# A change to a kernel

A Trainium2 kernel in raw Bass. Each change is traced through the code before it is run; then its result is given, and at the end why.

## The inputs

The reference program's inputs, by name, type and shape:

~~~text
L0_attn_x: float32 [1, 1024, 256]
L0_attn_norm_w: float32 [256]
L0_attn_wq: float32 [2048, 256]
L0_attn_wk: float32 [2048, 256]
L0_attn_wv: float32 [2048, 256]
L0_attn_wo: float32 [256, 2048]
L0_attn_qA: float32 [16, 256]
L0_attn_qB: float32 [2048, 16]
L0_attn_kA: float32 [16, 256]
L0_attn_kB: float32 [2048, 16]
L0_attn_vA: float32 [16, 256]
L0_attn_vB: float32 [2048, 16]
L0_attn_oA: float32 [16, 2048]
L0_attn_oB: float32 [256, 16]
L0_ffn_gate_w: float32 [8, 256]
L0_ffn_w1: float32 [8, 256, 176]
L0_ffn_w3: float32 [8, 256, 176]
L0_ffn_w2: float32 [8, 176, 256]
L0_ffn_sw1: float32 [256, 352]
L0_ffn_sw3: float32 [256, 352]
L0_ffn_sw2: float32 [352, 256]
L0_c: float32 [1, 256]
L0_wmod: float32 [256, 1536]
~~~

## The kernel

This version passes the check below. Parts that the changes do not touch are left out, as marked.

~~~python
import concourse.bass as bass
from concourse import mybir
from contextlib import ExitStack
T = 1024
D = 256
KD = D // 128
H = 16
DH = 128
WIN = 64
R = 16
PAIRS = H // 2
PW = 3 * 2 * DH
NB = T // 128
E = 8
FI = 176
CH = 14
SHARED = 3
GK = 2 * E + 1
UPW = 5 * 128
SCALE = DH ** -0.5
LORA_SCALE = 1.0 / R
LN_EPS = 1e-5
RMS_EPS = 1e-6
PE_STEP = [("S", 0), ("Q", 0), ("S", 1), ("Q", 1), ("T", 0), ("V", 0), ("G", 0), ("O", 0),
           ("S", 2), ("Q", 2), ("T", 1), ("X", 0), ("P", 0), ("V", 1), ("Q", 3), ("O", 1),
           ("S", 3), ("G", 1), ("Q", 4), ("T", 2), ("X", 1), ("V", 2), ("O", 2), ("Q", 5),
           ("W", 0), ("T", 3), ("G", 2), ("W", 1), ("X", 2), ("Q", 6), ("O", 3), ("Q", 7),
           ("X", 3), ("V", 3), ("W", 2), ("W", 3)]
ACT_STEP = [("E", 0), ("Q", 0), ("E", 1), ("Q", 1), ("T", 0), ("V", 0), ("O", 0), ("E", 2),
            ("Q", 2), ("GH", 0), ("T", 1), ("X", 0), ("V", 1), ("Q", 3), ("O", 1), ("E", 3),
            ("Q", 4), ("T", 2), ("X", 1), ("PH", 0), ("GH", 1), ("V", 2), ("O", 2), ("Q", 5),
            ("T", 3), ("X", 2), ("Q", 6), ("GH", 2), ("O", 3), ("Q", 7), ("X", 3), ("V", 3),
            ("GR", 0)]
DVE_STEP = [("M", 0), ("QA", 0), ("M", 1), ("QA", 1), ("N", 0), ("G", 0), ("QR", 0), ("M", 2),
            ("QA", 2), ("XL", 0), ("N", 1), ("P", 0), ("QR", 1), ("QA", 3), ("M", 3), ("G", 1),
            ("QR", 2), ("QA", 4), ("N", 2), ("XL", 1), ("W", 0), ("QR", 3), ("QA", 5), ("N", 3),
            ("G", 2), ("W", 1), ("XL", 2), ("QR", 4), ("QA", 6), ("QR", 5), ("QA", 7), ("XL", 3),
            ("W", 2), ("QR", 6), ("QR", 7), ("W", 3), ("GT", 0)]
POOL_STEP = [("QB", 0), ("QB", 1), ("GL", 0), ("QB", 2), ("PG", 0), ("QB", 3), ("PL", 0),
             ("QB", 4), ("GL", 1), ("QB", 5), ("QB", 6), ("GL", 2), ("QB", 7)]
PE_LAST = [("S", 0), ("S", 1), ("T", 0), ("S", 2), ("O", 0), ("S", 3), ("T", 1), ("X", 0),
           ("O", 1), ("T", 2), ("X", 1), ("O", 2), ("W", 0), ("T", 3), ("W", 1), ("X", 2),
           ("O", 3), ("X", 3), ("W", 2), ("W", 3), ("Z", 0), ("Z", 1)]
ACT_LAST = [("E", 0), ("E", 1), ("T", 0), ("E", 2), ("O", 0), ("T", 1), ("E", 3), ("X", 0),
            ("O", 1), ("T", 2), ("X", 1), ("O", 2), ("T", 3), ("X", 2), ("O", 3), ("X", 3),
            ("U", 0), ("ZR", 0), ("U", 1), ("ZH", 0), ("ZH", 1)]
DVE_LAST = [("M", 0), ("M", 1), ("N", 0), ("M", 2), ("N", 1), ("M", 3), ("XL", 0), ("N", 2),
            ("XL", 1), ("N", 3), ("W", 0), ("W", 1), ("XL", 2), ("XL", 3), ("W", 2), ("W", 3),
            ("ZN", 0), ("ZL", 0), ("ZL", 1)]
FILL_KINDS = "QVGP"
FILL_AT = {e: j for j, e in enumerate(e for e in PE_STEP if e[0] in FILL_KINDS)}
FILL_AT_6 = {e: j for j, e in enumerate(e for e in FILL_AT if e[0] != "G")}
QS_AHEAD = [0, 2, 4, 6, 1, 3, 5, 7]
AHEAD = ([("G", m) for m in range(3)]
         + [("Q", 0), ("Q", 2), ("V", 0), ("Q", 4), ("Q", 6), ("V", 1), ("Q", 1), ("Q", 3), ("V", 2),
            ("Q", 5), ("Q", 7), ("V", 3), ("P", 0), ("G1", 0), ("G1", 1), ("G1", 2)])
FILLS_AHEAD = len(AHEAD)
FILLS = len(FILL_AT)
def build(nc, x, cos_t, sin_t, mask, ident, c_col, w_mod, norm_w, w_qkv, w_o, lora_pairs, lora_all,
          gate_w, w_up, w_down, tie, out):
    f32, f32r, bf16 = mybir.dt.float32, mybir.dt.float32r, mybir.dt.bfloat16
    ALU, ACT, AX = mybir.AluOpType, mybir.ActivationFunctionType, mybir.AxisListType
    ctx = ExitStack()
    with ctx:
        def sb(name, shape, dt=f32):
            return ctx.enter_context(nc.sbuf_tensor(name, shape, dt))
        def sem(name):
            return ctx.enter_context(nc.semaphore(name))
        x_sb = sb("x_sb", [128, NB, D])
        res = sb("res", [128, NB, D])
        hi_t = sb("hi_t", [128, KD, T], f32r)
        lo_t = sb("lo_t", [128, KD, T], f32r)
        cos_sb = sb("cos_sb", [128, T])
        sin_sb = sb("sin_sb", [128, T])
        mask_sb = sb("mask_sb", [128, 2, 512], bf16)
        id_sb = sb("id_sb", [128, 128])
        id_bf = sb("id_bf", [128, 128], bf16)
        w_raw = sb("w_raw", [128, 2, KD, PW])
        w_hi = sb("w_hi", [128, 2, KD, PW], f32r)
        w_lo = sb("w_lo", [128, 2, KD, PW], f32r)
        lora_raw = sb("lora_raw", [96, 4 * D])
        lora_p = sb("lora_p", [96, 4 * D], f32r)
        lora_c = sb("lora_c", [96, 4 * D], f32r)
        wo_raw = sb("wo_raw", [128, 2, 2, D])
        wo_hi = sb("wo_hi", [128, 2, 2, D], f32r)
        wo_lo = sb("wo_lo", [128, 2, 2, D], f32r)
        q_t = sb("q_t", [128, 2, 2, T])
        k_t = sb("k_t", [128, 2, 2, WIN + T])
        v_sb = sb("v_sb", [128, 2, NB, 2 * DH])
        v_off = sb("v_off", [128, 2, NB, 2 * DH])
        qk_raw = sb("qk_raw", [128, 4, 512])
        rot_a = sb("rot_a", [128, 2, 512])
        rot_b = sb("rot_b", [128, 2, 512])
        probs = sb("probs", [128, 2, 512])
        probs_t = sb("probs_t", [128, 2, 512])
        o_norm = sb("o_norm", [128, 2, 512])
        o_hi = sb("o_hi", [128, 2, 512], f32r)
        o_lo = sb("o_lo", [128, 2, 512], f32r)
        neg_max = sb("neg_max", [128, 2, 4])
        row_sum = sb("row_sum", [128, 2, 4])
        row_inv = sb("row_inv", [128, 2, 4])
        mod_b = sb("mod_b", [128, 2, D])
        mod_c = sb("mod_c", [128, 2, KD])
        small = sb("small", [128, 488])
        gate_t = w_hi[0:GK, :, 1, 0:512]
        g_hi = w_hi[:, 0, 1, 512:512 + NB * E]
# ... lines 107 to 139 left out
        bank = [ctx.enter_context(nc.psum_tensor(f"bank{i}", [128, 512], f32)) for i in range(8)]
        S_BANK, PT_BANK, O_BANK, OT_BANK, W_BANK = bank[0:2], bank[2], bank[3], bank[4], bank[5]
        FILL_BANK = bank[6:8]
        LG_BANK = bank[0]
# ... lines 144 to 166 left out
        o_ready, o_kept, o_turned = sem("o_ready"), sem("o_kept"), sem("o_turned")
        oh_kept, ol_kept, w_ready, w_added = (
            sem("oh_kept"), sem("ol_kept"), sem("w_ready"), sem("w_added"))
# ... lines 170 to 189 left out
        def steps(eng, order, last_order, step):
            with eng.Fori(0, PAIRS // 2 - 1) as i:
                for slot in range(2):
                    step(i * 2 + slot, slot, i, order, FILL_AT)
            step(PAIRS - 2, 0, PAIRS // 2 - 1, [e for e in order if e[0][0] != "G"], FILL_AT_6)
            step(PAIRS - 1, 1, PAIRS // 2 - 1, last_order, {})
        def fill(p, j):
            at = FILLS_AHEAD + j
            bank_no = p * (FILLS // 2)
            return (FILL_BANK[at % 2][:, :], fill_kept[at % 2], bank_no + (at // 2 + 1),
                    bank_no + (at // 2 + 2), p * FILLS + (at + 1))
        def ahead(kind, n):
            return fill(0, AHEAD.index((kind, n)) - FILLS_AHEAD)
        def per_column(rows, row, n):
            return rows[:, row:row + 1, :].broadcast_to([128, n, D])
        def lo_of_weights(eng, count, slot, m):
            eng.wait_ge(w_hi_done, count)
            cols = slice(m * 256, m * 256 + 256)
            eng.tensor_tensor(out=w_lo[:, slot, :, cols], in0=w_raw[:, slot, :, cols],
                               in1=w_hi[:, slot, :, cols].bitcast(f32), op=ALU.subtract) \
                .then_inc(w_lo_done, 1)
            eng.wait_ge(w_lo_done, count)
        def gate_wo(eng, count, of, slot):
            eng.wait_ge(of[1], of[3])
            eng.tensor_tensor(out=wo_raw[:, slot], in0=wo_raw[:, slot],
                               in1=mod_b[:, 0:1].broadcast_to([128, 2, D]), op=ALU.mult) \
                .then_inc(wo_gated, 1)
            eng.wait_ge(wo_gated, count)
        def place(t, slot):
            head, cols = t // 2 % 2, (t % 2) * 512
            if t < 4:
                return q_t[:, slot, head, cols:cols + 512]
            return k_t[:, slot, head, WIN + cols:WIN + cols + 512]
        def raw_up(s):
            return w_raw[:, s % 2, s // 2, 0:UPW]
        def raw_down(s):
            return wo_raw[:, s % 2, s // 2]
# ... lines 227 to 230 left out
            def load_pair(p, slot):
                sp.dma_start(w_raw[:, slot], w_qkv[bass.ds(p, 1)].rearrange("o p k n -> (o p) k n")) \
                    .then_inc(ld_raw[slot], 16)
            def load_wo(p, slot):
                sp.dma_start(wo_raw[:, slot], w_o[bass.ds(p, 1)].rearrange("o p h n -> (o p) h n")) \
                    .then_inc(ld_wo[slot], 16)
            def load_lora(n):
                sp.dma_start(lora_raw[:, :], lora_pairs[bass.ds(n, 1)].rearrange("o r n -> (o r) n")) \
                    .then_inc(ld_lora, 16)
            def move_values(slot):
                sp.dma_start(v_off[0:64, slot, 1:NB], v_sb[64:128, slot, 0:NB - 1]) \
                    .then_inc(v_moved[slot], 16)
                sp.dma_start(v_off[64:128, slot, :], v_sb[0:64, slot, :]).then_inc(v_moved[slot], 16)
# ... lines 244 to 278 left out
            def load_up(c, s):
                sp.dma_start(raw_up(s), w_up[bass.ds(c, 1)].rearrange("o p n -> (o p) n")) \
                    .then_inc(ld_up[s], 16)
            def load_down(c, s):
                sp.dma_start(raw_down(s), w_down[bass.ds(c, 1)].rearrange("o p n -> (o p) n")) \
                    .then_inc(ld_down[s], 16)
# ... lines 285 to 289 left out
            def next_chunk(n, c, s):
                sp.wait_ge(up_w_lo, n - 3)
                load_up(c, s)
                sp.wait_ge(down_w_lo, n - 3)
                load_down(c, s)
# ... lines 295 to 308 left out
        def _(pool):
            pool.memset(k_t[:, :, :, 0:WIN], 0.0).then_inc(zeroed, 1)
            pool.wait_ge(zeroed, 1)
            def lo_of_wo(count, slot):
                pool.wait_ge(wo_hi_done, count)
                pool.tensor_tensor(out=wo_lo[:, slot], in0=wo_raw[:, slot],
                                   in1=wo_hi[:, slot].bitcast(f32), op=ALU.subtract) \
                    .then_inc(wo_lo_done, 1)
                pool.wait_ge(wo_lo_done, count)
            def rotate_b(count, half_count, of, free, i, cols):
                pool.wait_ge(of[1], of[3])
                pool.wait_ge(rotated, free)
                pool.tensor_tensor(out=rot_b[0:64, i % 2], in0=qk_raw[64:128, i % 4],
                                   in1=sin_sb[64:128, cols], op=ALU.mult).then_inc(rot_b_half, 1)
                pool.wait_ge(rot_b_half, half_count)
                pool.tensor_tensor(out=rot_b[64:128, i % 2], in0=qk_raw[0:64, i % 4],
                                   in1=sin_sb[0:64, cols], op=ALU.mult).then_inc(rot_b_done, 1)
                pool.wait_ge(rot_b_done, count)
            pool.wait_ge(lora_hi, 1)
# ... lines 328 to 348 left out
            for i, t in enumerate(QS_AHEAD):
                of, cols = ahead("Q", t), slice((t % 2) * 512, (t % 2) * 512 + 512)
                if i % 2:
                    rotate_b(i + 1, (i + 1) // 2, of, i + 3, i, cols)
                else:
                    pool.wait_ge(q_swap_done, i // 2 + 1)
                    pool.wait_ge(rotated, i + 3)
                    pool.tensor_tensor(out=rot_b[:, 0], in0=q_swapped[:, i // 2 % 2],
                                       in1=sin_swapped[:, cols], op=ALU.mult).then_inc(rot_b_done, 1)
                    pool.wait_ge(rot_b_done, i + 1)
            lo_of_wo(1, 0)
# ... lines 360 to 363 left out
            def step(p, slot, half, order, at):
                for kind, n in order:
                    if kind == "QB":
                        rotate_b(p * 8 + (9 + n), p * 8 + (5 + n), fill(p, at["Q", n]),
                                 p * 8 + (11 + n), n, slice((n % 2) * 512, (n % 2) * 512 + 512))
                    if kind == "GL":
                        lo_of_weights(pool, p * 3 + (7 + n), slot, n)
                    if kind == "PG":
                        gate_wo(pool, p + 2, fill(p, at["P", 0]), 1 - slot)
                    if kind == "PL":
                        lo_of_wo(p + 2, 1 - slot)
# ... lines 375 to 378 left out
            def lo_of_up(count, s):
                pool.wait_ge(up_w_hi, count)
                pool.tensor_tensor(out=w_lo[:, s % 2, 0, 0:UPW], in0=raw_up(s),
                                   in1=w_hi[:, s % 2, 0, 0:UPW].bitcast(f32), op=ALU.subtract) \
                    .then_inc(up_w_lo, 1)
                pool.wait_ge(up_w_lo, count)
            def lo_of_down(count, s):
                pool.wait_ge(down_w_hi, count)
                pool.tensor_tensor(out=wo_lo[:, s % 2, 0], in0=raw_down(s),
                                   in1=wo_hi[:, s % 2, 0].bitcast(f32), op=ALU.subtract) \
                    .then_inc(down_w_lo, 1)
                pool.wait_ge(down_w_lo, count)
# ... lines 391 to 402 left out
        def _(act):
# ... lines 404 to 410 left out
            def split_lora_hi(n, used):
                act.wait_ge(ld_lora, n * 16 + 16)
                if used is not None:
                    act.wait_ge(filled, used)
                act.activation(lora_p[:, :], lora_raw[:, :], ACT.Copy).then_inc(lora_hi, 1)
# ... lines 416 to 430 left out
            for half in range(2):
                act.wait_ge((h_done, h_done_1)[half], 1)
                at = slice(4 * half, 4 * half + 4)
                for b in range(4 * half, 4 * half + 4):
                    act.activation(sq_out[:, b], res[:, b], ACT.Square,
# ... lines 436 to 438 left out
            def keep(of, dst, scale):
                act.wait_ge(filled, of[4])
                act.activation(dst, of[0], ACT.Copy, scale=scale).then_inc(of[1], 1)
            def keep_projection(of, t, free):
                act.wait_ge(rotated, free)
                keep(of, qk_raw[:, t % 4], SCALE if t < 4 else 1.0)
            def swap(of, i):
                act.wait_ge(of[1], of[3])
                if i >= 4:
                    act.wait_ge(rot_b_done, i - 3)
                act.activation(q_swapped[0:64, i // 2 % 2], qk_raw[64:128, i % 4], ACT.Copy)
                act.activation(q_swapped[64:128, i // 2 % 2], qk_raw[0:64, i % 4], ACT.Copy) \
                    .then_inc(q_swap_done, 1)
            def keep_values(of, v, slot):
                keep(of, v_sb[:, slot, 2 * v:2 * v + 2].rearrange("p b d -> p (b d)"), 1.0)
            def hi_of_weights(of, slot, m):
                act.wait_ge(of[1], of[3])
                cols = slice(m * 256, m * 256 + 256)
                act.activation(w_hi[:, slot, :, cols], w_raw[:, slot, :, cols], ACT.Copy) \
                    .then_inc(w_hi_done, 1)
            def hi_of_wo(count, slot):
                act.wait_ge(wo_gated, count)
                act.activation(wo_hi[:, slot], wo_raw[:, slot], ACT.Copy).then_inc(wo_hi_done, 1)
            for m in range(3):
                hi_of_weights(ahead("G", m), 0, m)
            act.wait_ge(ld_small, 48)
            for n in range(4):
                k, half = n % 2, n // 2
                act.wait_ge(h_turned, n + 1)
                act.activation(hi_t[:, k, half * 512:half * 512 + 512], bank[2 + n][:, :],
                               ACT.Identity, scale=nw_sb[:, k:k + 1]).then_inc(h_hi, 1)
            split_lora_hi(1, 3)
            act.wait_ge(ld_id, 16)
            act.activation(id_bf[:, :], id_sb[:, :], ACT.Copy).then_inc(id_done, 1)
            act.wait_ge(squared, NB)
            for kind, n in AHEAD[3:]:
                if kind == "Q":
                    i = QS_AHEAD.index(n)
                    act.wait_ge(rotated, i + 1)
                    keep(ahead(kind, n), qk_raw[:, i % 4], SCALE if n < 4 else 1.0)
                    if i % 2 == 0:
                        swap(ahead(kind, n), i)
                if kind == "V":
                    keep_values(ahead(kind, n), n, 0)
            for m in range(3):
                hi_of_weights(ahead("G1", m), 1, m)
            hi_of_wo(1, 0)
            split_lora_hi(2, FILLS_AHEAD)
            def root_after(half):
                act.wait_ge(var_done, 2 + half)
                at = slice(4 * half, 4 * half + 4)
                act.activation(rstd[:, at], tmp8[:, at], ACT.Sqrt).then_inc(std_done, 1)
            def keep_z(n):
                k, half = n % 2, n // 2
                cols = slice(half * 512, half * 512 + 512)
                act.wait_ge(z_turned, n + 1)
                act.activation(h2_t[:, k, cols], FILL_BANK[k][:, :], ACT.Identity,
                               bias=mod_c[:, 0, k:k + 1], scale=mod_c[:, 1, k:k + 1]) \
                    .then_inc(z_kept, 1)
                act.activation(hi_t[:, k, cols], FILL_BANK[k][:, :], ACT.Identity,
                               bias=mod_c[:, 0, k:k + 1], scale=mod_c[:, 1, k:k + 1]) \
                    .then_inc(z_hi, 1)
            def hi_of_up(count, s):
                act.wait_ge(ld_up[s], count)
                act.activation(w_hi[:, s % 2, 0, 0:UPW], raw_up(s), ACT.Copy).then_inc(up_w_hi, 1)
            def step(p, slot, half, order, at):
                act.activation(small[:, 84:85], id_sb[:, 0:1], ACT.Exp)
                if at:
                    act.wait_ge(scored, p * 4 + 1)
                for kind, n in order:
                    unit = p * 4 + n
                    if kind == "Q":
                        keep_projection(fill(p, at[kind, n]), n, p * 8 + (9 + n))
                    if kind == "V":
                        keep_values(fill(p, at[kind, n]), n, 1 - slot)
                    if kind == "PH":
                        hi_of_wo(p + 2, 1 - slot)
                    if kind == "GH":
                        hi_of_weights(fill(p, at["G", n]), slot, n)
                    if kind == "GR":
                        last_one = max(j for e, j in at.items() if e[0] in "GP")
                        split_lora_hi(p + 3, fill(p, last_one)[4])
                    if kind == "E":
                        act.wait_ge(maxed, unit + 1)
                        for b in range(4):
                            last = act.activation(probs[:, n % 2, b * 128:b * 128 + 128],
                                                  S_BANK[n % 2][:, b * 128:b * 128 + 128], ACT.Exp,
                                                  bias=neg_max[:, n % 2, b:b + 1],
                                                  accum_out=row_sum[:, n % 2, b:b + 1])
                        last.then_inc(exped, 1)
                    if kind == "T":
                        act.wait_ge(p_turned, unit + 1)
                        act.activation(probs_t[:, n % 2], PT_BANK[:, :], ACT.Copy).then_inc(p_kept, 1)
                    if kind == "O":
                        act.wait_ge(o_ready, unit + 1)
                        act.wait_ge(summed, unit + 1)
                        for b in range(4):
                            last = act.activation(o_norm[:, n % 2, b * 128:b * 128 + 128],
                                                  O_BANK[:, b * 128:b * 128 + 128], ACT.Identity,
                                                  scale=row_inv[:, n % 2, b:b + 1])
                        last.then_inc(o_kept, 1)
                    if kind == "X":
                        act.wait_ge(o_turned, unit + 1)
                        act.activation(o_hi[:, n % 2], OT_BANK[:, :], ACT.Copy).then_inc(oh_kept, 1)
                    if kind == "U":
                        hi_of_up(16, n)
                    if kind == "ZR":
                        root_after(n)
                    if kind == "ZH":
                        keep_z(n)
            steps(act, ACT_STEP, ACT_LAST, step)
            def hi_of_down(count, s):
                act.wait_ge(ld_down[s], count)
                act.activation(wo_hi[:, s % 2, 0], raw_down(s), ACT.Copy).then_inc(down_w_hi, 1)
            def silu(c, slot):
                act.wait_ge(up_ready, c + 1)
                act.activation(qk_raw[:, slot], bank[2 + slot][:, :], ACT.Silu) \
                    .then_inc(silu_done, 1)
            def hi(c, slot):
                act.wait_ge(act_done, c + 1)
                act.activation(o_hi[:, slot], probs[:, slot], ACT.Copy).then_inc(act_hi, 1)
            root_after(1)
            for c in range(2):
                silu(c, c)
                hi_of_up(16, 2 + c)
            for n in range(2, 4):
                keep_z(n)
            for c in range(2):
                hi(c, c)
                hi_of_down(16, c)
            act.wait_ge(lg_done, 1)
            act.activation(sc, lg, ACT.Exp).then_inc(lg_exp, 1)
            silu(2, 0)
            hi_of_up(32, 0)
            act.wait_ge(gates_done, 1)
            act.activation(g_hi, t64, ACT.Copy).then_inc(g_hi_done, 1)
            for n in range(2):
                act.wait_ge(g_turned, n + 1)
                act.activation(gate_t[:, n], FILL_BANK[n][0:GK, :], ACT.Copy) \
                    .then_inc(gates_kept, 1)
            act.wait_ge(down_done, 1)
            hi(2, 0)
            hi_of_down(16, 2)
            def chunk(c, s, up_count, down_count):
                silu(c, s % 2)
                if up_count is not None:
                    hi_of_up(up_count, (s + 2) % 4)
                act.wait_ge(act_done, c + 1)
                act.wait_ge(down_done, c - 1)
                hi(c, s % 2)
                hi_of_down(down_count, s)
            chunk(3, 3, 32, 16)
            with act.Fori(1, CH // 2 - 1) as i:
                for s in range(4):
                    chunk(i * 4 + s, s, i * 16 + (16 + 16 * ((s + 2) // 4)), i * 16 + 16)
            for s in range(4):
                chunk(2 * CH - 4 + s, s, 16 * CH // 2 if s < 2 else None, 16 * CH // 2)
        @block.vector
        def _(dve):
            dve.sem_inc(ol_kept, 1)
            dve.sem_inc(w_added, 1)
            dve.sem_inc(rotated, 4)
            def mean_and_variance(source, blocks, base):
                for b in blocks:
                    dve.bn_stats(stats[:, b], source[:, b]).then_inc(stats_done, 1)
                dve.wait_ge(stats_done, base + len(blocks))
                for b in blocks:
                    dve.bn_aggr(mean_var[:, b], stats[:, b]).then_inc(stats_done, 1)
                dve.wait_ge(stats_done, base + 2 * len(blocks))
                at = slice(blocks[0], blocks[-1] + 1)
                dve.tensor_scalar(out=tmp8[:, at], in0=mean_var[:, at, 1], scalar1=LN_EPS,
                                  scalar2=None, op0=ALU.add).then_inc(var_done, 1)
            def invert(at, count):
                dve.wait_ge(std_done, count)
                dve.reciprocal(rstd[:, at], rstd[:, at]).then_inc(rstd_done, 1)
                dve.wait_ge(rstd_done, count)
            def normalise(dst, source, blocks, done):
                for b in blocks:
                    dve.tensor_scalar(out=dst[:, b], in0=source[:, b],
                                      scalar1=mean_var[:, b, 0:1], scalar2=rstd[:, b:b + 1],
                                      op0=ALU.subtract, op1=ALU.mult).then_inc(done, 1)
            dve.wait_ge(silu_c, 1)
            dve.tensor_copy(c_rep, sil_c.rearrange("p (k o) -> p k o", o=1)
                            .broadcast_to([128, KD, 128])).then_inc(c_spread, 1)
            dve.wait_ge(ld_x, 16)
            mean_and_variance(x_sb, range(NB), 0)
            def split_lora_lo(n):
                dve.wait_ge(lora_hi, n + 1)
                dve.tensor_tensor(out=lora_p[32:64], in0=lora_raw[32:64],
                                  in1=lora_p[32:64].bitcast(f32), op=ALU.subtract) \
                    .then_inc(lora_lo, 1)
            invert(slice(0, NB), 1)
            dve.scalar_tensor_tensor(out=shift, in0=mean_var[:, :, 0], scalar=-1.0, in1=rstd,
                                     op0=ALU.mult, op1=ALU.mult).then_inc(shifted, 1)
# ... lines 633 to 640 left out
            def fold(of, loaded, slot, m):
                dve.wait_ge(ld_raw[slot], loaded)
                dve.wait_ge(filled, of[4])
                view = w_raw[:, slot, :, m * 256:m * 256 + 256]
                dve.scalar_tensor_tensor(out=view, in0=of[0].rearrange("p (k n) -> p k n", k=KD),
                                         scalar=LORA_SCALE, in1=view, op0=ALU.mult, op1=ALU.add) \
                    .then_inc(of[1], 1)
            def fold_wo(of, loaded, slot):
                dve.wait_ge(ld_wo[slot], loaded)
                dve.wait_ge(filled, of[4])
                view = wo_raw[:, slot]
                dve.scalar_tensor_tensor(out=view, in0=of[0].rearrange("p (h n) -> p h n", h=2),
                                         scalar=LORA_SCALE, in1=view, op0=ALU.mult, op1=ALU.add) \
                    .then_inc(of[1], 1)
            def rotate_a(of, free, i, t):
                dve.wait_ge(of[1], of[3])
                dve.wait_ge(rotated, free)
                dve.tensor_tensor(out=rot_a[:, i % 2], in0=qk_raw[:, i % 4],
                                  in1=cos_sb[:, (t % 2) * 512:(t % 2) * 512 + 512], op=ALU.mult) \
                    .then_inc(rot_a_done, 1)
            def rotate(count, i, t, slot):
                dve.wait_ge(rot_a_done, count)
                dve.wait_ge(rot_b_done, count)
                dve.tensor_tensor(out=place(t, slot), in0=rot_a[:, i % 2], in1=rot_b[:, i % 2],
                                  op=ALU.add).then_inc(rotated, 1)
            for m in range(3):
                fold(ahead("G", m), 16, 0, m)
            for half in range(2):
                at = slice(4 * half, 4 * half + 4)
                dve.wait_ge(squared, 4 * half + 4)
                dve.tensor_scalar(out=tmp8[:, at], in0=ssq[:, at], scalar1=1.0 / D, scalar2=RMS_EPS,
                                  op0=ALU.mult, op1=ALU.add).then_inc(ms_done, 1)
                dve.wait_ge(rms_done, 1 + half)
                dve.reciprocal(rms[:, at], rms[:, at]).then_inc(ms_done, 1)
                dve.wait_ge(ms_done, 2 * half + 2)
                for b in range(4 * half, 4 * half + 4):
                    dve.tensor_scalar(out=h_norm[:, b], in0=res[:, b], scalar1=rms[:, b:b + 1],
                                      scalar2=None, op0=ALU.mult).then_inc(h_normed, 1)
            def lo_of_h(n):
                k, half = n % 2, n // 2
                cols = slice(half * 512, half * 512 + 512)
                dve.wait_ge(h_hi, n + 1)
                dve.scalar_tensor_tensor(out=lo_t[:, k, cols], in0=bank[2 + n][:, :],
                                         scalar=nw_sb[:, k:k + 1],
                                         in1=hi_t[:, k, cols].bitcast(f32), op0=ALU.mult,
                                         op1=ALU.subtract).then_inc(h_lo, 1)
            for n in range(4):
                lo_of_h(n)
            split_lora_lo(1)
            dve.wait_ge(mod_ready, 3)
            dve.tensor_copy(mod_c[:, 0], bank[0][:, 0:KD])
            dve.tensor_scalar(out=mod_c[:, 1], in0=bank[0][:, KD:2 * KD], scalar1=1.0, scalar2=None,
                              op0=ALU.add).then_inc(cols_kept, 1)
            gates = mod_b[:, :].rearrange("p a d -> p (a d)")
            dve.tensor_scalar(out=sgn_g, in0=bank[1][:, :], scalar1=0.0, scalar2=2.0,
                              op0=ALU.is_ge, op1=ALU.mult).then_inc(mod_kept, 1)
            dve.wait_ge(mod_kept, 1)
            dve.scalar_tensor_tensor(out=gates, in0=sgn_g, scalar=-1.0, in1=bank[1][:, :],
                                     op0=ALU.add, op1=ALU.mult).then_inc(mod_kept, 1)
            dve.wait_ge(mod_kept, 2)
            dve.tensor_scalar(out=gates, in0=gates, scalar1=0.25, scalar2=None,
                              op0=ALU.max).then_inc(mod_kept, 1)
            dve.wait_ge(mod_kept, 3)
            dve.scalar_tensor_tensor(out=gates, in0=sgn_g, scalar=-1.0, in1=gates, op0=ALU.add,
                                     op1=ALU.mult).then_inc(mod_kept, 1)
            dve.wait_ge(mod_kept, 4)
            dve.wait_ge(ld_tab, 64)
            for i, t in enumerate(QS_AHEAD):
                if i >= 2:
                    rotate(i - 1, i - 2, QS_AHEAD[i - 2], 0)
                rotate_a(ahead("Q", t), i + 3, i, t)
                view = res[:, 4 * (i // 2 % 2):4 * (i // 2 % 2) + 4]
                if i in (0, 2):
                    dve.tensor_tensor(out=view, in0=view, in1=per_column(mod_b, 0, 4),
                                      op=ALU.mult).then_inc(res_done, 1)
                if i in (1, 3):
                    dve.wait_ge(res_done, i)
                    dve.tensor_tensor(out=view, in0=view, in1=x_sb[:, 4 * (i // 2):4 * (i // 2) + 4],
                                      op=ALU.add).then_inc(res_done, 1)
            rotate(7, 6, QS_AHEAD[6], 0)
            fold_wo(ahead("P", 0), 16, 0)
            fold(ahead("G1", 0), 16, 1, 0)
            rotate(8, 7, QS_AHEAD[7], 0)
            fold(ahead("G1", 1), 16, 1, 1)
            fold(ahead("G1", 2), 16, 1, 2)
            gate_wo(dve, 1, ahead("P", 0), 0)
            for m in range(3):
                lo_of_weights(dve, m + 4, 1, m)
            dve.wait_ge(res_done, 4)
            def normal_after(half):
                blocks = range(4 * half, 4 * half + 4)
                dve.wait_ge(w_added, 4 * PAIRS - 1 + 2 * half)
                mean_and_variance(res, blocks, 2 * NB + 8 * half)
                invert(slice(4 * half, 4 * half + 4), 2 + half)
                normalise(z_sb, res, blocks, z_done)
            def lo_of_z(n):
                k, half = n % 2, n // 2
                cols = slice(half * 512, half * 512 + 512)
                dve.wait_ge(z_hi, n + 1)
                dve.tensor_tensor(out=lo_t[:, k, cols], in0=h2_t[:, k, cols],
                                  in1=hi_t[:, k, cols].bitcast(f32), op=ALU.subtract) \
                    .then_inc(z_lo, 1)
            def step(p, slot, half, order, at):
                if at:
                    dve.wait_ge(scored, p * 4 + 1)
                for kind, n in order:
                    unit = p * 4 + n
                    if kind == "M":
                        dve.wait_ge(scored, unit + 1)
                        dve.tensor_reduce(out=neg_max[:, n % 2],
                                          in_=S_BANK[n % 2][:, :].rearrange("p (b k) -> p b k", b=4),
                                          axis=AX.X, op=ALU.max, negate=True).then_inc(maxed, 1)
                    if kind == "N":
                        dve.wait_ge(exped, unit + 3)
                        dve.reciprocal(row_inv[:, n % 2], row_sum[:, n % 2]).then_inc(summed, 1)
                    if kind == "XL":
                        dve.wait_ge(oh_kept, unit + 1)
                        dve.tensor_tensor(out=o_lo[:, n % 2], in0=OT_BANK[:, :],
                                          in1=o_hi[:, n % 2].bitcast(f32), op=ALU.subtract) \
                            .then_inc(ol_kept, 1)
                    if kind == "W":
                        dve.wait_ge(w_ready, unit + 1)
                        dve.wait_ge(w_added, unit + 1)
                        view = res[:, 2 * n:2 * n + 2].rearrange("p b d -> p (b d)")
                        dve.tensor_tensor(out=view, in0=W_BANK[:, :], in1=view, op=ALU.add) \
                            .then_inc(w_added, 1)
                    if kind == "QA":
                        rotate_a(fill(p, at["Q", n]), p * 8 + (11 + n), n, n)
                    if kind == "QR":
                        rotate(p * 8 + (9 + n), n, n, 1 - slot)
                    if kind == "P":
                        fold_wo(fill(p, at["P", 0]), half * 16 + (16 + 16 * slot), 1 - slot)
                    if kind == "G":
                        fold(fill(p, at["G", n]), half * 16 + 32, slot, n)
                    if kind == "GT":
                        split_lora_lo(p + 3)
                    if kind == "ZN":
                        normal_after(n)
                    if kind == "ZL":
                        lo_of_z(n)
            steps(dve, DVE_STEP, DVE_LAST, step)
            normal_after(1)
            def multiply(c, slot):
                dve.wait_ge(silu_done, c + 1)
                if isinstance(c, int) and c < SHARED:
                    dve.tensor_tensor(out=probs[:, slot], in0=qk_raw[:, slot],
                                      in1=bank[4 + slot][:, :], op=ALU.mult).then_inc(act_done, 1)
                else:
                    dve.tensor_tensor(out=rot_a[:, slot], in0=qk_raw[:, slot],
                                      in1=bank[4 + slot][:, :], op=ALU.mult).then_inc(mul_done, 1)
                    dve.wait_ge(mul_done, c + (1 - SHARED))
                    dve.tensor_tensor(out=probs[:, slot], in0=rot_a[:, slot],
                                      in1=bank[6 + slot][:, :], op=ALU.mult).then_inc(act_done, 1)
            def lo(c, slot):
                dve.wait_ge(act_hi, c + 1)
                dve.tensor_tensor(out=o_lo[:, slot], in0=probs[:, slot],
                                  in1=o_hi[:, slot].bitcast(f32), op=ALU.subtract) \
                    .then_inc(act_lo, 1)
            for c in range(2):
                multiply(c, c)
            for c in range(2):
                lo(c, c)
            def by_block(view):
                return view.rearrange("p (b e) -> p b e", e=E)
            def spread(view):
                return view.rearrange("p (b o) -> p b o", o=1).broadcast_to([128, NB, E])
            done = [0]
            def then_wait(ins):
                done[0] += 1
                ins.then_inc(gating, 1)
                dve.wait_ge(gating, done[0])
            dve.wait_ge(logits, 1)
            then_wait(dve.tensor_reduce(out=m8, in_=by_block(LG_BANK[:, 0:NB * E]), axis=AX.X,
                                        op=ALU.max))
            dve.tensor_tensor(out=by_block(lg), in0=by_block(LG_BANK[:, 0:NB * E]), in1=spread(m8),
                              op=ALU.subtract).then_inc(lg_done, 1)
            dve.wait_ge(lg_exp, 1)
            then_wait(dve.tensor_reduce(out=m8, in_=by_block(sc), axis=AX.X, op=ALU.add))
            then_wait(dve.reciprocal(m8, m8))
            then_wait(dve.tensor_tensor(out=by_block(sc), in0=by_block(sc), in1=spread(m8),
                                        op=ALU.mult))
            for left, one_hot in ((sc, oh1), (lg, oh2)):
                then_wait(dve.tensor_reduce(out=m8, in_=by_block(left), axis=AX.X, op=ALU.max))
                then_wait(dve.tensor_tensor(out=by_block(t64), in0=by_block(left), in1=spread(m8),
                                            op=ALU.is_equal))
                then_wait(dve.tensor_tensor(out=t64, in0=t64, in1=tie_sb, op=ALU.mult))
                then_wait(dve.tensor_reduce(out=m8, in_=by_block(t64), axis=AX.X, op=ALU.max))
                then_wait(dve.tensor_tensor(out=by_block(one_hot), in0=by_block(t64),
                                            in1=spread(m8), op=ALU.is_equal))
                if left is sc:
                    then_wait(dve.scalar_tensor_tensor(out=lg, in0=oh1, scalar=-2.0, in1=sc,
                                                       op0=ALU.mult, op1=ALU.add))
            then_wait(dve.tensor_tensor(out=oh1, in0=oh1, in1=oh2, op=ALU.add))
            then_wait(dve.tensor_tensor(out=sc, in0=sc, in1=oh1, op=ALU.mult))
            then_wait(dve.tensor_reduce(out=m8, in_=by_block(sc), axis=AX.X, op=ALU.add))
            then_wait(dve.reciprocal(m8, m8))
            dve.tensor_tensor(out=by_block(t64), in0=by_block(sc), in1=spread(m8), op=ALU.mult) \
                .then_inc(gates_done, 1)
            dve.wait_ge(g_hi_done, 1)
# ... lines 840 to 846 left out
            def chunk(c, slot):
                multiply(c, slot)
                lo(c, slot)
            def output(half):
                dve.wait_ge(down_done, CH * (half + 1))
                for j in range(2):
                    b = 4 * half + 2 * j
                    dve.tensor_tensor(out=y_out[:, b:b + 2],
                                      in0=bank[j][:, :].rearrange("p (b d) -> p b d", b=2),
                                      in1=per_column(mod_b, 1, 2), op=ALU.mult).then_inc(y_scaled, 1)
                for j in range(2):
                    b = 4 * half + 2 * j
                    dve.wait_ge(y_scaled, 2 * half + 1 + j)
                    dve.tensor_tensor(out=y_out[:, b:b + 2], in0=y_out[:, b:b + 2],
                                      in1=res[:, b:b + 2], op=ALU.add).then_inc(y_done, 1)
# ... lines 862 to 872 left out
        def _(pe):
            def three(dst, lhs, rhs, contraction, **more):
                n = 0
                for at in contraction:
                    for a, b in ((0, 0), (0, 1), (1, 0)):
                        n += 1
                        last = pe.matmul(dst, lhs(a, at), rhs(b, at), start=n == 1,
                                         stop=n == 3 * len(contraction), **more)
                return last
            t_parts, w_parts, wo_parts, o_parts = (
                (hi_t, lo_t), (w_hi, w_lo), (wo_hi, wo_lo), (o_hi, o_lo))
            def modulation(dst, col, n):
                for k in range(KD):
                    last = pe.matmul(dst, c_rep[:, k], wm_sb[:, k, col:col + n], start=k == 0,
                                     stop=k == KD - 1)
                return last
            def lora(of, loaded, m):
                pe.wait_ge(lora_lo, loaded)
                pe.wait_ge(of[1], of[2])
                for k in range(KD):
                    last = pe.matmul(of[0][:, k * 256:k * 256 + 256],
                                     lora_c[:, m * 256 + k * 128:m * 256 + k * 128 + 128],
                                     lora_p[:, m * 256:m * 256 + 256], start=True, stop=True)
                last.then_inc(filled, 1)
            def lora_wo(of, loaded):
                pe.wait_ge(lora_lo, loaded)
                pe.wait_ge(of[1], of[2])
                for h in range(2):
                    last = pe.matmul(of[0][:, h * 256:h * 256 + 256],
                                     lora_p[:, 768 + h * 128:768 + h * 128 + 128],
                                     lora_c[:, 768:1024], start=True, stop=True)
                last.then_inc(filled, 1)
            def project(of, slot, t):
                head, half = t // 2 % 2, t % 2
                col = (t // 4) * 256 + head * 128
                pe.wait_ge(of[1], of[2])
                three(of[0], lambda a, k: w_parts[a][:, slot, k, col:col + 128],
                      lambda b, k: t_parts[b][:, k, half * 512:half * 512 + 512], range(KD)) \
                    .then_inc(filled, 1)
            def values(of, slot, v):
                pe.wait_ge(of[1], of[2])
                for i in range(2):
                    at = (2 * v + i) * 128
                    last = three(of[0][:, i * 256:i * 256 + 256],
                                 lambda a, k: t_parts[a][:, k, at:at + 128],
                                 lambda b, k: w_parts[b][:, slot, k, 512:768], range(KD))
                last.then_inc(filled, 1)
# ... lines 920 to 963 left out
            def turn_z(n):
                k, half = n % 2, n // 2
                pe.wait_ge(z_done, 4 * half + 4)
                if half:
                    pe.wait_ge(z_hi, k + 1)
                for b in range(4):
                    last = pe.transpose(FILL_BANK[k][:, b * 128:b * 128 + 128],
                                        z_sb[:, 4 * half + b, k * 128:k * 128 + 128], id_sb[:, :])
                last.then_inc(z_turned, 1)
# ... lines 973 to 1024 left out
                        pe.wait_ge(ol_kept, p * 4 + (2 * group + 3))
                        pe.wait_ge(w_added, unit + 1)
                        for i in range(2):
                            col = (2 * (n % 2) + i) * 128
                            last = three(W_BANK[:, i * 256:i * 256 + 256],
                                         lambda a, h: o_parts[a][:, h, col:col + 128],
                                         lambda b, h: wo_parts[b][:, slot, h], range(2))
                        last.then_inc(w_ready, 1)
                    if kind == "Q":
                        if n == 0:
                            pe.wait_ge(w_lo_done, p * 3 + 6)
                        project(of, 1 - slot, n)
                    if kind == "V":
                        values(of, 1 - slot, n)
                    if kind == "G":
                        lora(of, p + 3, n)
                    if kind == "P":
                        lora_wo(of, p + 3)
                    if kind == "Z":
                        turn_z(n)
            steps(pe, PE_STEP, PE_LAST, step)
            def clear():
                for j in range(2):
                    pe.matmul(bank[j][:, :], zero_bf, mask_sb[:, 0], start=True,
                              stop=False, skip_group_check=True)
            def up(c, slot, half):
                cols = slice(half * 512, half * 512 + 512)
                pe.wait_ge(up_w_lo, c + 1)
                for m in range(2):
                    last = three(bank[2 + 2 * m + slot][:, :],
                                 lambda a, k: w_parts[a][:, slot, 0, m * 256 + k * 128:
                                                         m * 256 + k * 128 + 128],
                                 lambda b, k: t_parts[b][:, k, cols], range(KD))
                return last
            def gate(slot, half):
                return pe.matmul(bank[6 + slot][:, :], w_hi[0:GK, slot, 0, 512:UPW],
                                 gate_t[:, half], start=True, stop=True)
            def up_and_gate(c, slot, half):
                pe.wait_ge(act_done, c - 1)
                up(c, slot, half)
                gate(slot, half).then_inc(up_ready, 1)
            def down(c, slot):
                pe.wait_ge(down_w_lo, c + 1)
                pe.wait_ge(act_lo, c + 1)
                for b in range(4):
                    dst = bank[b // 2][:, (b % 2) * 256:(b % 2) * 256 + 256]
                    for a, w in ((0, 0), (0, 1), (1, 0)):
                        last = pe.matmul(dst, o_parts[a][:, slot, b * 128:b * 128 + 128],
                                         wo_parts[w][:, slot, 0], start=False, stop=True,
                                         skip_group_check=True)
                last.then_inc(down_done, 1)
            pe.wait_ge(zeroed, 3)
            pe.wait_ge(z_lo, 2)
            up(0, 0, 0).then_inc(up_ready, 1)
            pe.wait_ge(w_added, 4 * PAIRS + 1)
            up(1, 1, 0).then_inc(up_ready, 1)
            for half in range(2):
                if half == 1:
                    turn_z(2)
                    turn_z(3)
                    pe.wait_ge(z_kept, 4)
                for b in range(4 * half, 4 * half + 4):
                    for k in range(KD):
                        last = pe.matmul(LG_BANK[:, b * E:b * E + E],
                                         h2_t[:, k, b * 128:b * 128 + 128], gw_sb[:, k],
                                         start=k == 0, stop=k == KD - 1)
            last.then_inc(logits, 1)
            pe.wait_ge(act_done, 1)
            up(2, 0, 0).then_inc(up_ready, 1)
            pe.wait_ge(lg_done, 1)
            clear()
            down(0, 0)
            pe.wait_ge(act_done, 2)
            up(3, 1, 0)
            down(1, 1)
            pe.wait_ge(gates_done, 2)
            pe.wait_ge(z_hi, 4)
            for n in range(2):
                for b in range(4):
                    last = pe.transpose(FILL_BANK[n][0:GK, b * 128:b * 128 + 128],
                                        g_cat[:, 4 * n + b], id_sb[:, :])
                last.then_inc(g_turned, 1)
            pe.wait_ge(gates_kept, 2)
            gate(1, 0).then_inc(up_ready, 1)
            with pe.Fori(1, CH // 2 - 1) as i:
                for slot in range(2):
                    up_and_gate(i * 2 + (slot + 2), slot, 0)
                    down(i * 2 + slot, slot)
            pe.wait_ge(z_lo, 4)
            for slot in range(2):
                up_and_gate(CH + slot, slot, 1)
                down(CH - 2 + slot, slot)
            for slot in range(2):
                up_and_gate(CH + 2 + slot, slot, 1)
                if slot == 0:
                    pe.wait_ge(y_scaled, 2)
                    clear()
                down(CH + slot, slot)
            with pe.Fori(CH // 2 + 1, CH - 1) as i:
                for slot in range(2):
                    up_and_gate(i * 2 + (slot + 2), slot, 1)
                    down(i * 2 + slot, slot)
            for slot in range(2):
                down(2 * CH - 2 + slot, slot)
def kernel(**inputs):
    import numpy as np
    import concourse.bacc as bacc
    from concourse.bass_utils import run_bass_kernel_spmd
    a = {k[3:]: np.asarray(v) for k, v in inputs.items()}
    f32 = np.float32
    theta = f32(1.0) / np.power(f32(10000.0), np.arange(DH // 2, dtype=f32) / f32(DH // 2))
    freqs = np.arange(T, dtype=f32)[:, None] * theta[None, :]
    cos_t = np.cos(np.concatenate([freqs, freqs], 1)).T
    sin = np.sin(freqs).T
    sin_t = np.concatenate([sin, -sin], 0)
    row, key = np.arange(64)[:, None], np.arange(128)[None, :]
    open_ = (key >= row + 1) & (key <= row + WIN)
    mask = np.zeros((2, 128, 4, 128), f32)
# ... lines 1143 to 1156 left out
    tie = np.tile(np.arange(E, 0, -1, dtype=f32), (128, NB))
    def by_pair(w):
        return w.reshape(PAIRS, 2 * DH, -1).transpose(0, 2, 1)
    w_qkv = np.concatenate([by_pair(a["attn_w" + m]) for m in "qkv"], 2)
    w_qkv = w_qkv.reshape(PAIRS, KD, 128, PW).transpose(0, 2, 1, 3)
    def groups(w):
        pad = [(0, 0)] * (w.ndim - 2) + [(0, 32 - R), (0, 0)]
        return np.concatenate([np.pad(w, pad)] * 3, w.ndim - 2)
# ... lines 1165 to 1171 left out
    def chunks(experts, shared):
        w = np.concatenate([shared, np.zeros((D, SHARED * 128 - 2 * FI), f32),
                            experts.transpose(1, 0, 2).reshape(D, E * FI)], 1)
        return w.reshape(KD, 128, CH, 128).transpose(2, 1, 0, 3).reshape(CH, 128, KD * 128)
# ... lines 1176 to 1190 left out
    for name, array in arrays.items():
        array = np.ascontiguousarray(array)
        given[f"in_{name}"] = array
        args[name] = nc.dram_tensor(f"in_{name}", array.shape, mybir.dt.from_np(array.dtype),
                                    kind="ExternalInput").ap()
    args["out"] = nc.dram_tensor("out_y", (T, D), mybir.dt.float32, kind="ExternalOutput").ap()
# ... lines 1197 to 1200 left out
~~~

## The check

Each version is built for the chip and then run in the instruction-level simulator with its race detector on. The run must end, and the outputs must be finite and agree with the reference within bounds. A version can fail by a data race, a semaphore race, a deadlock, NaN or inf, wrong values, a read of memory that it has not written, or a refusal by the build. The simulator fills memory that was never written with NaN and refuses most reads of bytes that still belong to an earlier tile.

## Change 1, to the kernel above

~~~diff
--- before.py
+++ after.py
@@ -39,14 +39,14 @@
 POOL_STEP = [("QB", 0), ("QB", 1), ("GL", 0), ("QB", 2), ("PG", 0), ("QB", 3), ("PL", 0),
              ("QB", 4), ("GL", 1), ("QB", 5), ("QB", 6), ("GL", 2), ("QB", 7)]
 PE_LAST = [("S", 0), ("S", 1), ("T", 0), ("S", 2), ("O", 0), ("S", 3), ("T", 1), ("X", 0),
-           ("O", 1), ("T", 2), ("X", 1), ("O", 2), ("W", 0), ("T", 3), ("W", 1), ("X", 2),
-           ("O", 3), ("X", 3), ("W", 2), ("W", 3), ("Z", 0), ("Z", 1)]
+           ("O", 1), ("T", 2), ("X", 1), ("O", 2), ("W", 0), ("T", 3), ("X", 2), ("W", 1),
+           ("O", 3), ("X", 3), ("W", 2), ("Z", 0), ("Z", 1), ("W", 3)]
 ACT_LAST = [("E", 0), ("E", 1), ("T", 0), ("E", 2), ("O", 0), ("T", 1), ("E", 3), ("X", 0),
-            ("O", 1), ("T", 2), ("X", 1), ("O", 2), ("T", 3), ("X", 2), ("O", 3), ("X", 3),
-            ("U", 0), ("ZR", 0), ("U", 1), ("ZH", 0), ("ZH", 1)]
+            ("O", 1), ("T", 2), ("X", 1), ("O", 2), ("T", 3), ("X", 2), ("U", 0), ("O", 3),
+            ("ZR", 0), ("X", 3), ("U", 1), ("ZH", 0), ("ZH", 1)]
 DVE_LAST = [("M", 0), ("M", 1), ("N", 0), ("M", 2), ("N", 1), ("M", 3), ("XL", 0), ("N", 2),
-            ("XL", 1), ("N", 3), ("W", 0), ("W", 1), ("XL", 2), ("XL", 3), ("W", 2), ("W", 3),
-            ("ZN", 0), ("ZL", 0), ("ZL", 1)]
+            ("XL", 1), ("N", 3), ("W", 0), ("W", 1), ("XL", 2), ("ZV", 0), ("XL", 3), ("ZN", 0),
+            ("W", 2), ("W", 3), ("ZL", 0), ("ZL", 1)]
 FILL_KINDS = "QVGP"
 FILL_AT = {e: j for j, e in enumerate(e for e in PE_STEP if e[0] in FILL_KINDS)}
 FILL_AT_6 = {e: j for j, e in enumerate(e for e in FILL_AT if e[0] != "G")}
~~~

### Trace

1. The diff, hunk by hunk.
 - `PE_LAST`: ("X",2) moves ahead of ("W",1), and ("Z",0), ("Z",1) move ahead of ("W",3). This touches OT_BANK, W_BANK, FILL_BANK, o_hi/o_lo, o_turned, w_ready and z_turned.
 - `ACT_LAST`: ("U",0) moves before ("O",3), ("ZR",0) between O3 and X3, and ("U",1) after X3. This touches w_hi slots 0 and 1, up_w_hi, var_done, std_done and oh_kept.
 - `DVE_LAST`: a new ("ZV",0) follows XL2, and ("ZN",0) moves after XL3 and before W2, W3. This touches stats, mean_var, tmp8, rstd, z_sb and res.

2. Are the Z counts still good? The last pair has p = 7, units 28 to 31. w_added starts at 1 from `dve.sem_inc(w_added, 1)`, and each W adds 1. After W1 of p = 7 it is 1+30 = 31. `normal_after(0)` waits for 4*8-1 = 31, and W0, W1 cover res blocks 0 to 3. ZN before W2 therefore reads finished blocks, while W2, W3 write blocks 4 to 7. This closes on `dve.wait_ge(w_added, 4 * PAIRS - 1 + 2 * half)`.

3. Does PE Z before W3 block? `turn_z(0)` waits z_done >= 4, made by DVE ZN, which now stands before W2 and W3 in the DVE list. Z itself asks nothing of W3. It writes FILL_BANK, while W3 writes W_BANK. This move alone adds no cycle.

4. X2 before W1 on PE: who still reads o_hi? PE W for n = 1 reads `o_parts[a][:, h, col:col + 128]` with h in 0, 1 and col = 256, 384, so both slots of o_hi and o_lo. Its wait is `ol_kept >= p*4 + (2*group+3)`. The definition of group is left out. With n = 0, 1 as the first group the count is 31, which is the seed 1, plus 28, plus XL0 and XL1. W1 thus consumes units 28 and 29.

5. ACT X2 writes `o_hi[:, n % 2]`, that is slot 0, columns 0 to 511, for unit 30. Its only printed wait is `act.wait_ge(o_turned, unit + 1)`, 31. In the old list PE ran W1 and then X2. The increment on X2's transpose followed W1's matmuls, and the Trainium skill's TensorE page says that MATMULs complete in program order. That carried W1's reads ahead of ACT's write. Now PE issues X2 first, so o_turned = 31 can arrive with W1 not begun.

6. Does another wait restore the order? ACT between X1 and X2 has O2 (o_ready, summed) and T3 (p_turned). PE issues O2 and T3 before W1, and DVE's N2 stands before its W0, so none carries W1's completion. In the other direction, W1 waits `w_added >= 30`, made by DVE W0, which precedes XL2 and does not depend on ACT X2. W1's reads of o_hi[:, 0, 256:512] and ACT's write of the same bytes are unordered. Left-out PE waits in X cannot help, because X2 is ahead of W1 on that queue.

7. o_lo is different: DVE runs W1, which waits `w_ready >= unit + 1`, before XL2 writes o_lo slot 0. That side closes. The steady `PE_STEP` keeps ("W",1) before ("X",2), so only the last pair loses the order.

8. Does ("ZV",0) do anything? The DVE step is printed whole and has branches for M, N, XL, W, QA, QR, P, G, GT, ZN and ZL only. ZV falls through and emits nothing, so variance comes only from ZN.

9. ACT ZR0 waits `var_done >= 2`. The x pass gives 1, and ZN0 gives the second. ACT order: O3, ZR0, X3. DVE order: XL3, ZN0. XL3 waits `oh_kept >= 32`, which is ACT X3, the 32nd X. X3 is behind ZR0, ZR0 needs ZN0, and ZN0 is behind XL3. That is a cycle. Left-out lines could in principle raise var_done, but `root_after(1)` asking for 3 fits exactly x, ZN0 and the final `normal_after(1)`.

10. U0 early: it writes w_hi slot 0, columns 0 to 639 of k = 0. PE's pair 7 issues no projection, and pair 6 filled from slot 1. ACT's E0 follows scored of pair 7, after those fills. The raw load is awaited by `ld_up[s]`. Nothing is found here.

11. Two faults stand. The o_hi overwrite is unordered on every schedule and occurs at ACT X2 and PE W1. The hang comes later, at ACT ZR0 and DVE XL3. With the race detector on, the conflict on o_hi slot 0 should be met first. The deadlock would be the result if the race went unreported before the stop.

Verdict before the run: it fails with a data race (chance of passing: 2 in 100).

### Result

The version failed with a data race.

~~~text
RaceCondition: Single-core race (core 0)
WRITE(o_hi) without proper synchronization with prior op READ(o_hi) which is PE instruction #2000, but this WRITE is only synchronized with PE instructions through #1998.
Prior Instruction I-3660 :  PE Matmult out=[dt.float32@bank5_set:[[512, 128], [1, 256]]] in=[dt.float32r@wo_lo_set+512:[[1024, 128], [1, 256]], dt.float32r@o_hi_set+256:[[1024, 128], [1, 128]]] start_tensor_calc=False stop_tensor_calc=False tile_size=(128, 128) tile_position=(0, 0) 
Current Instruction I-1364 : ACT Activation wait:S[o_turned]>=31 out=[dt.float32r@o_hi_set:[[1024, 128], [1, 512]]] in=[dt.float32@bank4_set:[[512, 128], [1, 512]], 0, 1, 0] func=ActivationFunctionType.Copy  update:S[oh_kept]++1
~~~

## Trying a fix

Steps 5 and 6 found it: PE #2000 is W1's o_hi read at +256; ACT X2, waiting o_turned >= 31, is ordered only through PE #1998. PE needs W1 before X2. Steps 8 and 9 found the deadlock; a ZV branch must supply variance before XL3.

~~~diff
--- before.py
+++ after.py
@@ -40,5 +40,5 @@
              ("QB", 4), ("GL", 1), ("QB", 5), ("QB", 6), ("GL", 2), ("QB", 7)]
 PE_LAST = [("S", 0), ("S", 1), ("T", 0), ("S", 2), ("O", 0), ("S", 3), ("T", 1), ("X", 0),
-           ("O", 1), ("T", 2), ("X", 1), ("O", 2), ("W", 0), ("T", 3), ("X", 2), ("W", 1),
+           ("O", 1), ("T", 2), ("X", 1), ("O", 2), ("W", 0), ("T", 3), ("W", 1), ("X", 2),
            ("O", 3), ("X", 3), ("W", 2), ("Z", 0), ("Z", 1), ("W", 3)]
 ACT_LAST = [("E", 0), ("E", 1), ("T", 0), ("E", 2), ("O", 0), ("T", 1), ("E", 3), ("X", 0),
@@ -728,8 +728,10 @@
                 lo_of_weights(dve, m + 4, 1, m)
             dve.wait_ge(res_done, 4)
-            def normal_after(half):
+            def variance_after(half):
                 blocks = range(4 * half, 4 * half + 4)
                 dve.wait_ge(w_added, 4 * PAIRS - 1 + 2 * half)
                 mean_and_variance(res, blocks, 2 * NB + 8 * half)
+            def normal_after(half):
+                blocks = range(4 * half, 4 * half + 4)
                 invert(slice(4 * half, 4 * half + 4), 2 + half)
                 normalise(z_sb, res, blocks, z_done)
@@ -775,4 +777,6 @@
                     if kind == "GT":
                         split_lora_lo(p + 3)
+                    if kind == "ZV":
+                        variance_after(n)
                     if kind == "ZN":
                         normal_after(n)
@@ -780,4 +784,5 @@
                         lo_of_z(n)
             steps(dve, DVE_STEP, DVE_LAST, step)
+            variance_after(1)
             normal_after(1)
             def multiply(c, slot):
~~~

W1's reads again precede the X2 transpose that raises o_turned to 31. ZV0 raises var_done to 2 after XL2, so ACT passes ZR0 and X3, then DVE passes XL3 and ZN0. The stats_done bases stay 16 and 24, and both halves still get one variance pass. The remaining risk is the left-out SP loads behind the earlier U0 and an alias of z_sb in the left-out views; both likely hold. Chance of passing: 85 in 100.

The patched version passed the check.

The run confirms the two edits together; no run tested the W1/X2 order or the `ZV` branch alone, so the hang of step 9 is not proven, and the patched version was not run on a chip. The patch cures the race and fills in the `ZV` entry that emitted nothing. The words "needs" and "must" above are too strong: by the printed waits, ACT could instead wait for `w_ready` >= 30 before X2, and ZR0 could go back behind X3. Neither was run. It gives up one part of the change, PE's X2 ahead of W1; the early U0, ZR0 and Z entries stay.

## Why change 1 failed

A semaphore orders only the PE work issued up to its increment; the code and the message give this rule. Before the change W1 preceded X2 on PE, and the TensorE page's in-order completion of MATMULs carried W1's reads ahead of ACT's write. A chip is exposed too: the architecture page calls unsynchronised concurrent access a real hazard, and W1 could multiply overwritten values. How often is not run.

The trace in hindsight. The trace's forecast was right. Step 5 decided it, and step 6 ruled out the other waits; both hold.

The counts recompute: 31 for `ol_kept`, 30 and 31 for `w_added`, 31 for `o_turned`, 32 for `oh_kept`. The first run settles the doubt of step 11: the race is reported before any hang.

Step 9's hang was never run by itself, but printed lines support it. The patched version lacks that cycle, since `variance_after(n)` now runs at ZV, ahead of XL3.

Step 4's group value rested on left-out lines; step 9 partly rested on unseen `var_done` increments.

To carry over. When a hand-written per-engine order is permuted, check for each producer moved ahead of a reader on the same queue whether its semaphore had also been releasing that reader's buffer for overwrite by another engine. Then follow the new orders across engines for a wait cycle.
